# A change to a kernel

A Trainium2 kernel in Tile for eight cores. Each change is traced through the code before it is run; then its result is given, and at the end why.

## The inputs

From the reference program:

~~~python
kernel_name = 'mk_early_fusion_d1_tok_img768_r4_d3c0bb'
~~~

The reference program's inputs, by name, type and shape, before any split over the cores:

~~~text
x: bfloat16 [16, 3, 224, 224]
txt: bfloat16 [16, 128, 192]
L0_tok_W: bfloat16 [192, 768]
L0_tok_b: bfloat16 [192]
L0_tok_class_token: bfloat16 [192]
L0_tok_pos_emb: bfloat16 [197, 192]
L0_attn_sc_token: bfloat16 [1, 196, 192]
L0_attn_W_qkv: bfloat16 [192, 576]
L0_attn_W_proj: bfloat16 [192, 192]
L0_attn_b_proj: bfloat16 [192]
L0_ffn_gate_w: bfloat16 [8, 192]
L0_ffn_w1: bfloat16 [8, 192, 768]
L0_ffn_b1: bfloat16 [8, 768]
L0_ffn_w2: bfloat16 [8, 768, 192]
L0_ffn_b2: bfloat16 [8, 192]
~~~

## The kernel

This version passes the check below.

~~~python
from contextlib import ExitStack, nullcontext
import concourse.bass as bass
from concourse import mybir
from concourse.libnrt import PhysicalAddress, get_dma_mask_from_physical, logical_to_physical_core_id
from concourse.masks import make_identity, make_upper_triangular
BF = mybir.dt.bfloat16
F32 = mybir.dt.float32
AF = mybir.ActivationFunctionType
OP = mybir.AluOpType
AX = mybir.AxisListType
D, H, DH, E, HID = 192, 12, 16, 8, 768
NT = (99, 98, 128)
OFF = (226, 0, 98)
NQ, NK = 325, 521
QT = ((0, 128), (128, 128), (256, 69))
QW = (0, 128, 197)
KT = ((0, 128), (128, 128), (256, 128), (384, 128), (512, 9))
def input_shard_spec():
    return {
        "x": (("core_a", "core_b", "hbm"), None, None, None),
        "txt": (("core_a", "core_b", "hbm"), None, None),
    }
def kernel(tc, ins, outs):
    nc = tc.nc
    out = outs[0][:]
    ins = {n: v[:] for n, v in ins.items()}
    with tc.sbuf_pool(name="const", bufs=1) as cp:
        k = load_inputs(tc, nc, ins, cp)
        mine = [cp.tile([128, 3, D], BF, name="mine%d" % s) for s in range(2)]
        landing = [nc.dram_tensor("landing%d" % s, [8, 325, D], BF)[:] for s in range(2)]
        good = fast(tc, nc, k, mine, cp)
        n_good = nc.values_load(good[:, 0:1], min_val=0, max_val=128)
        for s in range(2):
            gather(tc, nc, out, mine, landing, s)
        with tc.If(n_good < 128, preferred_fallthrough_block=False):
            slow(tc, nc, k, mine, good)
            for s in range(2):
                gather(tc, nc, out, mine, landing, s, split=False)
def gather(tc, nc, out, mine, landing, s, split=True):
    ov = out.rearrange("(r s) n d -> s r n d", s=2)[s]
    eng = [mybir.EngineType.Pool, mybir.EngineType.SP] + ([mybir.EngineType.Activation] if s and split else [])
    m, land = mine[s], landing[s]
    cut = 60
    pieces = ((197, 325), (0, 1 + 2 * cut), (1 + 2 * cut, 197))
    sends = ((2, 0, 128, 0), (0, 0, cut, 1), (0, 98, 99, 1), (0, cut, 98, 2))
    with tc.collective(replica_groups=[list(range(8))], shared_outs=[land], sems=3 if split else 1, alternate_barrier_sems=True) as cc:
        for arm in tc.SwitchCoreId(eng):
            rank, root, masks = place(arm)
            to = land[rank]
            for t, p0, p1, sem in sends:
                if t == 2:
                    dst, src = to[197:325, :], m[:, 2, :]
                elif p0 == 98:
                    dst, src = to[0:1, :], m[98:99, 0, :]
                else:
                    dst = to[1 + 2 * p0:1 + 2 * p1, :].rearrange("(p t) d -> p (t d)", t=2)
                    src = m[p0:p1, 0:2, :].rearrange("p t d -> p (t d)")
                cc.remote_dma(dst, src, remote_sem=cc.sems[sem if split else 0], pid=root.pnc, routing_id=root.rid, dma_engine_mask=masks[rank])
            if rank == 0:
                bits = sum(m.bit_count() for m in masks)
                if not split:
                    cc.wait_inc(cc.sems[0], 4 * bits, acquire=[land])
                    nc.sync.dma_start(out=ov, in_=land)
                for sem, (c0, c1) in enumerate(pieces if split else ()):
                    cc.wait_inc(cc.sems[sem], (2 if sem == 1 else 1) * bits, acquire=[land[:, c0:c1, :]])
                    (nc.scalar if s and sem == 1 else nc.sync).dma_start(out=ov[:, c0:c1], in_=land[:, c0:c1, :])
def place(arm):
    rank = arm.logical % 8
    phys = [logical_to_physical_core_id(arm.logical - rank + r, arm.node_id_4, trn_type="TRN2") for r in range(8)]
    root = PhysicalAddress.from_phys(phys[0])
    return rank, root, [get_dma_mask_from_physical(p, phys[0]) for p in phys]
class K:
    pass
def row(v):
    return v.rearrange("(o d) -> o d", o=1)
def load_inputs(tc, nc, ins, cp):
    k = K()
    k.ins = ins
    x = ins["x"]
    k.x = [cp.tile([96, 14, 224], BF, name="x_sb%d" % b) for b in range(2)]
    def load_x(b, hh, eng):
        for c in range(3):
            src = x[b, c].rearrange("(g q) w -> q g w", q=16)
            eng.dma_start(out=k.x[b][32 * c + hh:32 * c + 32:2, :, 0:216], in_=src[:, :, 8 * hh:8 * hh + 216])
    k.w = cp.tile([96, 2, 768], BF, name="w_sb")
    k.txt = cp.tile([128, 2, D], BF, name="txt")
    nc.sync.dma_start(out=k.w[:], in_=ins["L0_tok_W"].rearrange("(a p) f -> p a f", p=96))
    load_x(0, 0, nc.scalar)
    load_x(0, 1, nc.sync)
    nc.sync.dma_start(out=k.txt[:], in_=ins["txt"].rearrange("b n d -> n b d"))
    k.ident = cp.tile([128, 128], BF, name="ident")
    make_identity(nc, k.ident[:])
    k.bmov = cp.tile([96, D], BF, name="bmov")
    nc.vector.memset(k.bmov[:], 0.0)
    nc.gpsimd.dma_start(out=k.bmov[0:1, :], in_=row(ins["L0_tok_b"]))
    nc.gpsimd.dma_start(out=k.bmov[1:2, :], in_=row(ins["L0_tok_class_token"]))
    k.pos = cp.tile([128, 2, D], BF, name="pos")
    pe = ins["L0_tok_pos_emb"]
    nc.gpsimd.dma_start(out=k.pos[0:98, :, :], in_=pe[1:197, :].rearrange("(p t) d -> p t d", t=2))
    nc.gpsimd.dma_start(out=k.pos[98:99, 0, :], in_=pe[0:1, :])
    k.sc = cp.tile([98, 2, D], BF, name="sc")
    wq = ins["L0_attn_W_qkv"].rearrange("(a p) f -> p a f", p=96)
    k.wqk = cp.tile([96, 2, 4, 128], BF, name="wqk")
    nc.vector.memset(k.wqk[:, :, :, 96:128], 0.0)
    k.wv = cp.tile([96, 2, D], BF, name="wv")
    for a in range(2):
        nc.sync.dma_start(out=k.wqk[:, a, :, 0:96], in_=wq[:, a, 0:2 * D].rearrange("p (i f) -> p i f", f=96))
    nc.sync.dma_start(out=k.sc[:], in_=ins["L0_attn_sc_token"][0].rearrange("(a p) d -> p a d", p=98))
    nc.sync.dma_start(out=k.wv[:], in_=wq[:, :, 2 * D:3 * D])
    k.gw = cp.tile([8, D], BF, name="gw")
    nc.sync.dma_start(out=k.gw[:], in_=ins["L0_ffn_gate_w"])
    load_x(1, 0, nc.sync)
    load_x(1, 1, nc.sync)
    k.wp = cp.tile([97, 2, D], BF, name="wp")
    nc.sync.dma_start(out=k.wp[0:96, :, :], in_=ins["L0_attn_W_proj"].rearrange("(a p) f -> p a f", p=96))
    nc.sync.dma_start(out=k.wp[96:97, 1, :], in_=row(ins["L0_attn_b_proj"]))
    k.w1 = cp.tile([97, E, 2, HID], BF, name="w1")
    k.w2 = cp.tile([128, E, 6, D], BF, name="w2")
    k.b2 = cp.tile([128, D], BF, name="b2")
    nc.vector.memset(k.b2[:], 0.0)
    nc.sync.dma_start(out=k.b2[0:8, :], in_=ins["L0_ffn_b2"])
    nc.sync.dma_start(out=k.w1[96:97, :, 1, :], in_=ins["L0_ffn_b1"].flatten().rearrange("(o e f) -> o e f", o=1, e=E))
    for e in range(0, E, 4):
        nc.sync.dma_start(out=k.w1[0:96, e:e + 4, :, :],
                          in_=ins["L0_ffn_w1"][e:e + 4].rearrange("e (a p) f -> p e a f", p=96))
        nc.sync.dma_start(out=k.w2[:, e:e + 4, :, :],
                          in_=ins["L0_ffn_w2"][e:e + 4].rearrange("e (a p) f -> p e a f", p=128))
    return k
def constants(tc, nc, k, cp):
    k.bst = cp.tile([96, 99], BF, name="bst")
    nc.vector.memset(k.bst[:], 0.0)
    nc.vector.memset(k.bst[0:2, 98:99], 1.0)
    nc.vector.memset(k.bst[0:1, 0:98], 1.0)
    nc.vector.memset(k.bst[0:1, 98:99], 0.0)
    k.hm = cp.tile([128, 6], F32, name="hm")
    nc.vector.reduce_sum(k.hm[:], k.ident[:, 0:96].rearrange("p (j d) -> p j d", d=16), axis=AX.X)
    k.bm = cp.tile([108, H], F32, name="bm")
    nc.vector.reduce_sum(k.bm[:], k.ident[0:108, 0:108].rearrange("p (j d) -> p j d", d=9), axis=AX.X)
    k.neg = cp.tile([128, 3], F32, name="neg")
    nc.vector.memset(k.neg[:], -0.5)
    k.h0 = cp.tile([128, 6, D], F32, name="h0")
    k.h1 = cp.tile([128, 6, D], F32, name="h1")
    k.tri = cp.tile([128, 128], BF, name="tri")
    k.ones = cp.tile([128, 128], BF, name="ones")
    k.iota = cp.tile([128, 128], BF, name="iota")
    k.io = cp.tile([128, 128], F32, name="io")
    k.slot = cp.tile([128, 1], F32, name="slot")
    k.rec = cp.tile([128, 2, 2, 3, 6], F32, name="rec")
    k.pm = cp.tile([128, 2, 3, E], F32, name="pm")
def late_constants(nc, k, mine):
    make_upper_triangular(nc, k.tri[:])
    nc.gpsimd.memset(k.ones[:], 1.0)
    nc.gpsimd.iota(k.io[:], pattern=[[1, 128]], base=1, channel_multiplier=0, allow_small_or_imprecise_dtypes=True)
    nc.gpsimd.tensor_copy(k.iota[:], k.io[:])
    nc.gpsimd.iota(k.slot[:], pattern=[[0, 1]], base=1, channel_multiplier=1, allow_small_or_imprecise_dtypes=True)
    nc.gpsimd.memset(k.rec[:], 1.0)
    nc.gpsimd.memset(k.pm[:], 0.0)
    for s in range(2):
        nc.gpsimd.memset(mine[s][:], 0.0)
def fast(tc, nc, k, mine, cp):
    nc.scalar.preload_act_table_set("natural_log_exp_and_others")
    constants(tc, nc, k, cp)
    with tc.sbuf_pool(name="f_one", bufs=1) as p1, tc.sbuf_pool(name="f_two", bufs=2) as p2, \
            tc.sbuf_pool(name="f_many", bufs=4) as pn, \
            tc.psum_pool(name="f_big", bufs=2) as pb, tc.psum_pool(name="f_acc", bufs=1) as pa, \
            tc.psum_pool(name="f_m", bufs=3) as pm, ExitStack() as ctx:
        f = K()
        f.p1, f.p2, f.pn, f.pb, f.pa, f.pm = p1, p2, pn, pb, pa, pm
        f.mv = {}
        ctx.enter_context(tc.manual_schedule(engines={mybir.EngineType.PE, mybir.EngineType.Activation}))
        f.zero = p1.tile([128, 512], BF, name="zero")
        nc.vector.memset(f.zero[:], 0.0)
        f.rest = pa.tile([128, 512], F32, name="acc")
        busy(nc, f, 8)
        buffers(nc, f)
        weights_T(tc, nc, k, f, cp)
        busy(nc, f, 3)
        for _ in embed(tc, nc, k, f, 0):
            pass
        shared_T(nc, k, f)
        busy(nc, f, 3)
        heads = qkv(tc, nc, k, f, 0)
        next(heads)
        shared_keys(nc, k, f)
        busy(nc, f, 4)
        for _ in range(2):
            next(heads)
        late_constants(nc, k, mine)
        late_buffers(nc, f)
        side, late = Side(), Side()
        heads1 = qkv(tc, nc, k, f, 1)
        side.start(shared_values(nc, k, f), heads, embed(tc, nc, k, f, 1), heads1)
        for s, i in attention(tc, nc, k, f):
            if (s, i) == (0, 22):
                side.drain()
            elif (s, i) == (1, 1):
                side.start(post(tc, nc, k, f, 0))
            elif (s, i) == (1, 3):
                late.start(heads1)
            side.step()
            late.step()
        side.drain()
        side.start(post(tc, nc, k, f, 1))
        for _ in experts(nc, k, f, 0, mine, late=lambda: gates(nc, f, 1)):
            side.step()
        side.drain()
        with tc.high_priority():
            every = shared_range(tc, nc, k, p1, cp)
        for i, _ in enumerate(experts(nc, k, f, 1, mine)):
            if i == 8:
                row = p1.tile([1, 128, 2], F32, name="good_row")
                low = p1.tile([128, 2], F32, name="low")
                with tc.high_priority():
                    nc.vector.tensor_reduce(low[:, 1:2], every[:, :, 0:8], axis=AX.XY, op=OP.min)
                    nc.vector.tensor_reduce(low[:, 0:1], every[:], axis=AX.XY, op=OP.min)
                    nc.sync.dma_start(out=row[:], in_=low[:])
            if i == 13:
                good = cp.tile([1, 2], mybir.dt.int32, name="good")
                total = p1.tile([1, 2], F32, name="total")
                nc.vector.reduce_sum(total[:], row[:].rearrange("o p c -> o c p"), axis=AX.X)
                nc.vector.tensor_copy(good[:], total[:])
    return good
def shared_range(tc, nc, k, p1, cp):
    ok = p1.tile([128, 72 + 48], F32, name="ok")
    o1 = p1.tile([128, 72], F32, name="o1")
    rec = k.rec[:].rearrange("p a b c d -> p (a b c d)")
    nc.vector.tensor_scalar(o1[:], rec, 1e-30, None, OP.is_ge)
    nc.vector.scalar_tensor_tensor(ok[:, 0:72], rec, 1e20, o1[:], OP.is_le, OP.mult)
    nc.vector.tensor_scalar(ok[:, 72:120], k.pm[:].rearrange("p a b c -> p (a b c)"), 128.5, None, OP.is_le)
    okp = p1.tile([128, 2], F32, name="okp")
    nc.vector.tensor_reduce(okp[:, 0:1], ok[:, 0:72], axis=AX.X, op=OP.min)
    nc.vector.tensor_reduce(okp[:, 1:2], ok[:, 72:120], axis=AX.X, op=OP.min)
    mine = cp.tile([128, 16], BF, name="my_good")
    every = cp.tile([128, 8, 16], BF, name="all_good")
    nc.vector.tensor_copy(mine[:].rearrange("p (c f) -> p c f", c=2), okp[:].unsqueeze(2).broadcast_to([128, 2, 8]))
    with tc.collective(replica_groups=[list(range(8))], shared_outs=[every[:]], sems=1) as cc:
        cc.remote_dma_broadcast_einops(every[:], mine[:], remote_sem=cc.sems[0], repeat="R p f -> S p R f")
        cc.wait_inc(cc.sems[0], 16, acquire=[every[:]])
    return every
class Side:
    def __init__(self):
        self.stages, self.wait = [], 0
    def start(self, *stages):
        self.stages, self.wait = list(stages), 0
    def step(self):
        while self.stages and self.wait <= 0:
            self.wait = next(self.stages[0], None)
            if self.wait is None:
                self.stages.pop(0)
                self.wait = 0
        self.wait -= 1
    def drain(self):
        for st in self.stages:
            while next(st, None) is not None:
                pass
        self.stages = []
def buffers(nc, f):
    p1 = f.p1
    f.kT = [p1.tile([128, 2, NK + 7], BF, name="kT%d" % s) for s in range(2)]
    f.qm = [p1.tile([128, H, NQ + 3], BF, name="qm%d" % s) for s in range(2)]
    f.q = [p1.tile([128, 2, NQ + 3], BF, name="q%d" % s) for s in range(2)]
    f.va = [p1.tile([128, 3, H, 17], BF, name="va%d" % s) for s in range(2)]
    f.oT = [p1.tile([97, 2, 384], BF, name="oT%d" % s) for s in range(2)]
    f.xn2 = [p1.tile([128, 3, D + 10], BF, name="xn2%d" % s) for s in range(2)]
    f.g = [p1.tile([128, 3, 128], BF, name="g%d" % s) for s in range(2)]
    f.lg = [p1.tile([128, 3, E], F32, name="lg%d" % s) for s in range(2)]
    f.Ps = [p1.tile([128, 3, E, 128], BF, name="P%d" % s) for s in range(2)]
    f.PT = [p1.tile([128, E, NQ + 3], BF, name="PT%d" % s) for s in range(2)]
    f.pb8 = [p1.tile([128, E, NQ + 3], BF, name="pb8%d" % s) for s in range(2)]
    f.o = [p1.tile([128, 3, D], BF, name="o%d" % s) for s in range(2)]
    f.kl = p1.tile([128, 2, H, 9], BF, name="kl")
    f.vs = p1.tile([128, H, 17], BF, name="vs")
    nc.vector.memset(f.vs[:, :, 16:17], 1.0)
    nc.vector.memset(f.kl[:], 0.0)
    for s in range(2):
        nc.vector.memset(f.va[s][:, :, :, 16:17], 1.0)
def busy(nc, f, n, cols=512):
    for _ in range(n):
        nc.tensor.matmul(f.rest[:, 0:cols], f.zero[:, 0:128], f.zero[:, 0:cols], start=True, stop=True)
def late_buffers(nc, f):
    for s in range(2):
        nc.gpsimd.memset(f.oT[s][96:97, 1, :], 1.0)
        nc.gpsimd.memset(f.xn2[s][:, :, D:D + 10], 1.0)
        nc.gpsimd.memset(f.g[s][:], 0.0)
        nc.gpsimd.memset(f.lg[s][:], 0.0)
def weights_T(tc, nc, k, f, cp):
    k.wT = cp.tile([96, 8, D], BF, name="wT")
    k.gwT = cp.tile([96, 2, 8], BF, name="gwT")
    k.scT = cp.tile([96, 2, 196], BF, name="scT")
    wv = k.w[:].rearrange("e a (q j) -> e j a q", j=8)
    wd = cp.tile([96, 8, 2, 96], BF, name="wd")
    with tc.high_priority():
        for j in range(0, 8, 2):
            nc.vector.tensor_copy(wd[:, j:j + 2, :, :], wv[:, j:j + 2, :, :])
    for j2 in range(2):
        m = f.pm.tile([128, 512], F32, name="m")
        pt = m[:].bitcast(BF)
        for jj in range(4):
            for a in range(2):
                nc.tensor.transpose(pt[0:96, jj * D + a * 96:jj * D + (a + 1) * 96], wd[:, j2 * 4 + jj, a, :], k.ident[0:96, 0:96])
        busy(nc, f, 1)
        with tc.high_priority():
            nc.vector.tensor_copy(k.wT[:, 4 * j2:4 * j2 + 4, :].rearrange("p j d -> p (j d)"), pt[0:96, 0:4 * D])
def shared_T(nc, k, f):
    m = f.pm.tile([128, 512], F32, name="m")
    pc = m[:].bitcast(BF)
    for a in range(2):
        for i in range(2):
            nc.tensor.transpose(pc[0:96, a * 196 + i * 98:a * 196 + (i + 1) * 98], k.sc[:, i, a * 96:(a + 1) * 96], k.ident[0:98, 0:98])
        nc.tensor.transpose(pc[0:96, 400 + a * 8:408 + a * 8], k.gw[:, a * 96:(a + 1) * 96], k.ident[0:8, 0:8])
    nc.scalar.copy(k.scT[:].rearrange("p a d -> p (a d)"), pc[0:96, 0:392])
    nc.scalar.copy(k.gwT[:].rearrange("p a d -> p (a d)"), pc[0:96, 400:416])
def shared_keys(nc, k, f):
    f.vl = f.p1.tile([108, H, 17], BF, name="vl")
    f.xrep = f.p1.tile([96, 2, H, 9], BF, name="xrep")
    for a in range(2):
        nc.gpsimd.tensor_copy(f.xrep[:, a, :, :], k.scT[:, a:a + 1, 187:196].broadcast_to([96, H, 9]))
    for c in range(2):
        m = f.pm.tile([128, 512], F32, name="m")
        for a in range(2):
            nc.tensor.matmul(m[:, 0:196], k.wqk[:, a, 2 + c, :], k.scT[:, a, :], start=a == 0, stop=a == 1)
        nc.scalar.copy(f.kT[0][:, c, NQ:NK], m[:, 0:196])
        nc.gpsimd.tensor_copy(f.kT[1][:, c, NQ:NK], f.kT[0][:, c, NQ:NK])
        nc.gpsimd.tensor_mul(f.kl[:, c, 6 * c:6 * c + 6, :], f.kT[0][:, c:c + 1, 512:NK].broadcast_to([128, 6, 9]),
                             k.hm[:].unsqueeze(2).broadcast_to([128, 6, 9]))
def shared_values(nc, k, f):
    m = f.pm.tile([128, 512], F32, name="m")
    for a in range(2):
        nc.tensor.matmul(m[:, 0:D], k.scT[:, a, 59:187], k.wv[:, a, :], start=a == 0, stop=a == 1)
    nc.vector.tensor_copy(f.vs[:, :, 0:16], m[:, 0:D].rearrange("p (h d) -> p h d", d=16))
    yield 1
    m = f.pm.tile([128, 512], F32, name="m")
    for a in range(2):
        nc.tensor.matmul(m[0:108, 0:D], f.xrep[:, a, :, :].rearrange("p h j -> p (h j)"), k.wv[:, a, :],
                         start=a == 0, stop=a == 1)
    nc.vector.tensor_mul(f.vl[:, :, 0:16], m[0:108, 0:D].rearrange("p (h d) -> p h d", d=16),
                         k.bm[:].unsqueeze(2).broadcast_to([108, H, 16]))
    nc.vector.tensor_copy(f.vl[:, :, 16:17], k.bm[:].unsqueeze(2))
def embed(tc, nc, k, f, s):
    xv = k.x[s][:].rearrange("p g (w j) -> p (g w) j", j=16)[:, :, 0:8].rearrange("p (i t) j -> p j t i", t=2)
    xd = f.p1.tile([96, 8, 2, 98], BF, name="xd%d" % s)
    if s:
        for j in range(0, 8, 2):
            nc.gpsimd.tensor_copy(xd[:, j:j + 2, :, :], xv[:, j:j + 2, :, :])
    else:
        nc.scalar.copy(xd[:, 0:2, :, :], xv[:, 0:2, :, :])
        with tc.high_priority():
            nc.vector.tensor_copy(xd[:, 4:6, :, :], xv[:, 4:6, :, :])
            nc.vector.tensor_copy(xd[:, 6:8, :, :], xv[:, 6:8, :, :])
            nc.vector.tensor_copy(xd[:, 2:4, :, :], xv[:, 2:4, :, :])
    f.mv[s] = mv = f.p1.tile([128, 3, 2], F32, name="mv%d" % s)
    nc.vector.memset(mv[:], 1.0)
    if s == 0:
        nc.scalar.copy(k.h0[:, 2, :], k.txt[:, 0, :])
    else:
        nc.gpsimd.tensor_copy(k.h0[:, 5, :], k.txt[:, 1, :])
    with tc.high_priority():
        stats(nc, f.p2, k.h0, s, 2, mv)
    for t in (1, 0):
        m = f.pm.tile([128, 512], F32, name="m")
        n = NT[t]
        bias = [(k.bst[:, 0:n], k.bmov[:], n)]
        parts = [(xd[:, j, t, :], k.wT[:, j, :], 98) for j in (4, 5, 0, 1, 6, 7, 2, 3)]
        parts = parts + bias if t else bias + parts
        for i, (l, r, rows) in enumerate(parts):
            nc.tensor.matmul(m[0:rows, 0:D], l, r, start=i == 0, stop=i == 8)
            if i in (2, 5):
                yield 1
        with tc.high_priority():
            nc.vector.tensor_add(k.h0[0:n, s * 3 + t, :], m[0:n, 0:D], k.pos[0:n, t, :])
            stats(nc, f.p2, k.h0, s, t, mv)
        yield 1
def transposed(nc, k, f, src, dst, both=False):
    for a in range(2):
        m = f.pm.tile([128, 512], F32, name="m")
        pt = m[:].bitcast(BF)
        for t in range(3):
            n = NT[t]
            nc.tensor.transpose(pt[0:96, OFF[t]:OFF[t] + n], src[0:n, t, a * 96:(a + 1) * 96], k.ident[0:n, 0:n])
        if both and a == 0:
            nc.scalar.copy(dst[0:96, a, 0:NQ], pt[0:96, 0:NQ])
        else:
            nc.vector.tensor_copy(dst[0:96, a, 0:NQ], pt[0:96, 0:NQ])
def qkv(tc, nc, k, f, s):
    xn = f.p2.tile([128, 3, D], BF, name="xn")
    with tc.high_priority():
        y = rstd(nc, f.p2, k.neg, f.mv[s], act=s == 0)
    if s:
        yield 2
    with tc.high_priority() if s == 0 else nullcontext():
        scaled(nc, y, k.h0, s, f.mv[s], xn)
    xT = f.p2.tile([96, 2, 384], BF, name="xT")
    nc.gpsimd.tensor_copy(xT[:, :, NQ:384], k.scT[:, :, 0:59])
    yield 2
    with tc.high_priority():
        transposed(nc, k, f, xn, xT, both=s == 0)
    yield 2
    for c in range(2):
        m = f.pm.tile([128, 512], F32, name="m")
        for a in range(2):
            nc.tensor.matmul(m[:, 0:NQ], k.wqk[:, a, c, :], xT[:, a, 0:NQ], start=a == 0, stop=a == 1)
        if (s, c) == (0, 0):
            nc.scalar.copy(f.q[s][:, c, 0:NQ], m[:, 0:NQ])
        else:
            nc.vector.tensor_copy(f.q[s][:, c, 0:NQ], m[:, 0:NQ])
            yield 1
        m = f.pm.tile([128, 512], F32, name="m")
        for a in range(2):
            nc.tensor.matmul(m[:, 0:NQ], k.wqk[:, a, 2 + c, :], xT[:, a, 0:NQ], start=a == 0, stop=a == 1)
        nc.vector.tensor_copy(f.kT[s][:, c, 0:NQ], m[:, 0:NQ])
        for j in range(6):
            (nc.gpsimd if s and c == 0 and j >= 4 else nc.vector).tensor_scalar_mul(f.qm[s][:, 6 * c + j, 0:NQ], f.q[s][:, c, 0:NQ], k.hm[:, j:j + 1])
        if c == 0:
            for i in range(3):
                m = f.pm.tile([128, 512], F32, name="m")
                for a in range(2):
                    nc.tensor.matmul(m[:, 0:D], xT[:, a, i * 128:(i + 1) * 128], k.wv[:, a, :], start=a == 0, stop=a == 1)
                nc.vector.tensor_copy(f.va[s][:, i, :, 0:16], m[:, 0:D].rearrange("p (h d) -> p h d", d=16))
                if s:
                    yield 1
            if s:
                yield None
        yield 1
def attention(tc, nc, k, f):
    units = []
    for s in range(2):
        units += [(s, g, hp, kt) for g in range(2) for hp in range(3) for kt in range(4)]
        units.insert(25 * s + (8, 10)[s], (s, None, None, None))
    probs, acc = {}, [None]
    pl = [f.p2.tile([108, NQ], BF, name="pl") for s in range(2)]
    def scores(unit):
        s, g, hp, kt = unit
        u = f.pb.tile([128, 2, 512], F32, name="u")
        if g is None:
            for c in range(2):
                nc.tensor.matmul(u[0:108, 0, 0:NQ], f.kl[:, c, :, :].rearrange("p h j -> p (h j)"), f.q[s][:, c, 0:NQ],
                                 start=c == 0, stop=c == 1)
            nc.scalar.activation(pl[s][:], u[0:108, 0, 0:NQ], AF.Exp, scale=0.25)
            return
        for hh in range(2):
            nc.tensor.matmul(u[:, hh, 0:NQ], f.kT[s][:, g, kt * 128:(kt + 1) * 128], f.qm[s][:, 6 * g + 2 * hp + hh, 0:NQ],
                             start=True, stop=True)
        e = f.pn.tile([128, 2, NQ], BF, name="e")
        nc.scalar.activation(e[:], u[:, :, 0:NQ], AF.Exp, scale=0.25)
        probs[unit] = e
    def last_keys(s, g):
        for i, q0 in enumerate(QW):
            nc.tensor.matmul(acc[0][:, i, :, :].rearrange("p h d -> p (h d)"), pl[s][:, q0:q0 + 128],
                             f.vl[:, 6 * g:6 * g + 6, :].rearrange("p h d -> p (h d)"), start=False, stop=False,
                             skip_group_check=True)
    def values(unit):
        s, g, hp, kt = unit
        if g is None:
            last_keys(s, 0)
            return
        new = (hp, kt) == (0, 0)
        if new:
            bank = f.pm.tile([128, 512], F32, name="m") if g else f.pa.tile([128, 512], F32, name="acc")
            acc[0] = bank[:, 0:306].rearrange("p (i h d) -> p i h d", i=3, d=17)
        e = probs.pop(unit)
        for hh in range(2):
            h = 2 * hp + hh
            vv = f.va[s][:, kt, 6 * g + h, :] if kt < 3 else f.vs[:, 6 * g + h, :]
            for i, q0 in enumerate(QW):
                nc.tensor.matmul(acc[0][:, i, h, :], e[:, hh, q0:q0 + 128], vv, start=new and hh == 0 and i == 0,
                                 stop=hp == 2 and kt == 3 and hh == 1, skip_group_check=True)
        if new and g == 1:
            last_keys(s, 1)
        if (hp, kt) == (2, 3):
            with tc.high_priority():
                rec = k.rec[:, s, g, :, :]
                ao = f.p2.tile([128, 3, 6, 17], F32, name="ao")
                nc.vector.tensor_copy(ao[:], acc[0])
                nc.vector.reciprocal(rec, ao[:, :, :, 16])
                nc.vector.tensor_mul(f.o[s][:, :, 96 * g:96 * g + 96].rearrange("p i (h d) -> p i h d", d=16),
                                     ao[:, :, :, 0:16], rec.unsqueeze(3).broadcast_to([128, 3, 6, 16]))
    scores(units[0])
    scores(units[1])
    for i, unit in enumerate(units):
        if i + 2 < len(units):
            scores(units[i + 2])
        values(unit)
        yield divmod(i, 25)
def post(tc, nc, k, f, s):
    oT, xn, g = f.oT[s], f.xn2[s], f.g[s]
    for a in range(2):
        m = f.pm.tile([128, 512], F32, name="m")
        pt = m[:].bitcast(BF)
        for i in range(3):
            nc.tensor.transpose(pt[0:96, i * 128:(i + 1) * 128], f.o[s][:, i, a * 96:(a + 1) * 96], k.ident[:])
        nc.vector.tensor_copy(oT[0:96, a, :], pt[0:96, 0:384])
    yield 2
    for t in range(3):
        i, n = s * 3 + t, NT[t]
        c = OFF[t] if t else OFF[t] + 256 - QW[2]
        m = f.pm.tile([128, 512], F32, name="m")
        for a in range(2):
            r = 96 + a
            nc.tensor.matmul(m[0:n, 0:D], oT[0:r, a, c:c + n], k.wp[0:r, a, :], start=a == 0, stop=a == 1)
        nc.vector.tensor_add(k.h1[0:n, i, :], m[0:n, 0:D], k.h0[0:n, i, :])
    with tc.high_priority() if s == 0 else nullcontext():
        layernorm(nc, f.p2, k.neg, k.h1, s, xn)
    yield 7 if s else 7
    xT = f.p2.tile([96, 2, NQ], BF, name="xT2")
    transposed(nc, k, f, xn, xT)
    yield 2
    pg = f.pm.tile([128, 512], F32, name="m")
    lg = f.lg[s]
    for t in range(3):
        n, c = NT[t], OFF[t]
        for a in range(2):
            nc.tensor.matmul(pg[0:n, t * E:(t + 1) * E], xT[:, a, c:c + n], k.gwT[:, a, :], start=a == 0, stop=a == 1)
    for t in range(3):
        n = NT[t]
        nc.vector.tensor_copy(lg[0:n, t, :], pg[0:n, t * E:(t + 1) * E])
    f.m8 = m8 = f.p2.tile([128, 3, 8], F32, name="m8")
    f.mk = mk = f.p2.tile([128, 3, E], BF, name="mk")
    for t in range(3):
        nc.vector.max(m8[:, t, :], lg[:, t, :])
    nc.vector.tensor_tensor(mk[:], lg[:], m8[:, :, 1:2].broadcast_to([128, 3, E]), OP.is_ge)
    f.ex = f.p2.tile([128, 3, E], F32, name="ex")
    nc.vector.tensor_sub(f.ex[:], lg[:], m8[:, :, 0:1].broadcast_to([128, 3, E]))
    yield 3
    if s == 0:
        gates(nc, f, s)
    pc = f.pm.tile([128, 512], F32, name="m")
    for t in range(3):
        n = NT[t]
        for b in range(t):
            nc.tensor.matmul(pc[0:n, t * E:(t + 1) * E], k.ones[0:NT[b], 0:n], mk[0:NT[b], b, :], start=b == 0, stop=False)
        nc.tensor.matmul(pc[0:n, t * E:(t + 1) * E], k.tri[0:n, 0:n], mk[0:n, t, :], start=t == 0, stop=True)
    pmb = f.p2.tile([128, 3, E], BF, name="pmb")
    for t in range(3):
        n = NT[t]
        nc.vector.tensor_mul(k.pm[0:n, s, t, :], pc[0:n, t * E:(t + 1) * E], mk[0:n, t, :])
    nc.vector.tensor_copy(pmb[:], k.pm[:, s, :, :])
    f.P = P = f.Ps[s]
    for hf in range(2):
        for t in range(3):
            n = NT[t]
            nc.vector.tensor_tensor(P[0:n, t, 4 * hf:4 * hf + 4, :], k.iota[0:n, :].unsqueeze(1).broadcast_to([n, 4, 128]),
                                    pmb[0:n, t, 4 * hf:4 * hf + 4].unsqueeze(2).broadcast_to([n, 4, 128]), OP.is_equal)
    yield 1
    with tc.high_priority():
        slot_to_token(nc, k, f, s, pmb)
    yield 2
    f.xs = f.p2.tile([105, 2, E * 128], BF, name="xs")
    for hf in range(2):
        for a in range(2):
            m = f.pm.tile([128, 512], F32, name="m")
            r = 96 + 9 * a
            for t in range(3):
                n = NT[t]
                nc.tensor.matmul(m[0:r, :], xn[0:n, t, a * 96:a * 96 + r], P[0:n, t, 4 * hf:4 * hf + 4, :].rearrange("p e c -> p (e c)"),
                                 start=t == 0, stop=t == 2)
            if s and a:
                nc.scalar.copy(f.xs[0:r, a, hf * 512:(hf + 1) * 512], m[0:r, :])
            else:
                nc.vector.tensor_copy(f.xs[0:r, a, hf * 512:(hf + 1) * 512], m[0:r, :])
            yield 1 if s else 2
def gates(nc, f, s):
    mk = f.mk
    bc = [128, 3, E]
    ex = f.ex
    sm = f.p2.tile([128, 2, 3], F32, name="sm")
    nc.scalar.activation(ex[:], ex[:], AF.Exp)
    if s:
        nc.scalar.preload_act_table_set("gelu_and_others")
    nc.vector.reduce_sum(sm[:, 0, :], ex[:], axis=AX.X)
    nc.vector.tensor_mul(ex[:], ex[:], mk[:])
    nc.vector.reduce_sum(sm[:, 1, :], ex[:], axis=AX.X)
    nc.vector.scalar_tensor_tensor(sm[:, 0, :], sm[:, 0, :], 1e-9, sm[:, 1, :], OP.mult, OP.add)
    nc.vector.reciprocal(sm[:, 1, :], sm[:, 0, :])
    nc.vector.tensor_mul(f.xn2[s][:, :, D + 1:D + 9], ex[:], sm[:, 1, :].unsqueeze(2).broadcast_to(bc))
    nc.gpsimd.tensor_copy(f.g[s][:, :, 0:E], f.xn2[s][:, :, D + 1:D + 9])
def slot_weights(nc, k, f, s):
    g = f.g[s]
    pw = f.pm.tile([128, 512], F32, name="m")
    for e in range(E):
        nc.tensor.matmul(pw[:, e:e + 1], f.xs[96:105, 1, e * 128:(e + 1) * 128], k.ident[96:105, 97 + e:98 + e], start=True, stop=True)
    f.ws = f.p2.tile([128, E], F32, name="ws")
    nc.vector.tensor_copy(f.ws[:], pw[:, 0:E])
    f.gT = f.p2.tile([128, NQ], BF, name="gT")
    m = f.pm.tile([128, 512], F32, name="m")
    pt = m[:].bitcast(BF)
    for t in range(3):
        n = NT[t]
        nc.tensor.transpose(pt[:, OFF[t]:OFF[t] + n], g[0:n, t, :], k.ident[0:n, 0:n])
    nc.vector.tensor_copy(f.gT[:], pt[:, 0:NQ])
def slot_to_token(nc, k, f, s, pmb):
    m = f.pm.tile([128, 512], F32, name="m")
    pt = m[:].bitcast(BF)
    for t in range(3):
        n = NT[t]
        nc.tensor.transpose(pt[0:E, OFF[t]:OFF[t] + n], pmb[0:n, t, :], k.ident[0:n, 0:n])
    pT = f.p2.tile([E, NQ + 3], BF, name="pT")
    nc.vector.memset(pT[:, NQ:NQ + 3], 0.0)
    nc.vector.tensor_copy(pT[:, 0:NQ], pt[0:E, 0:NQ])
    hop = nc.dram_tensor("positions%d" % s, [E, NQ + 3], BF)[:]
    nc.sync.dma_start(out=hop, in_=pT[:])
    nc.sync.dma_start(out=f.pb8[s][:].rearrange("p e n -> p (e n)"),
                      in_=hop.rearrange("(o e) n -> o (e n)", o=1).broadcast_to([128, E * (NQ + 3)]))
def slots_of(nc, k, f, s, e):
    (nc.vector if s or e > 5 else nc.gpsimd).tensor_scalar(f.PT[s][:, e, :], f.pb8[s][:, e, :], k.slot[:], None, OP.is_equal)
def experts(nc, k, f, s, mine, late=None):
    xs = f.xs
    Y = f.p2.tile([128, E, D], BF, name="Y")
    hid = {}
    def first(e):
        u = f.pb.tile([128, 2, 512], F32, name="u")
        for c in range(6):
            for a in range(2):
                r = 96 + a
                nc.tensor.matmul(u[:, c // 3, (c % 3) * 128:(c % 3) * 128 + 128], k.w1[0:r, e, a, c * 128:(c + 1) * 128],
                                 xs[0:r, a, e * 128:(e + 1) * 128], start=a == 0, stop=a == 1)
        hid[e] = f.p2.tile([128, 2, 384], BF, name="hT")
        nc.scalar.activation(hid[e][:], u[:, :, 0:384], AF.Gelu)
    def combine(t, es, m, c, start):
        n = NT[t]
        if start:
            nc.tensor.matmul(m[0:n, c:c + D], f.gT[:, OFF[t]:OFF[t] + n], k.b2[:], start=c == 0, stop=False, skip_group_check=True)
        for e in es:
            nc.tensor.matmul(m[0:n, c:c + D], f.PT[s][:, e, OFF[t]:OFF[t] + n], Y[:, e, :], start=False, stop=e == E - 1, skip_group_check=True)
    def finish(t, m, c):
        n = NT[t]
        nc.vector.tensor_add(mine[s][0:n, t, :], m[0:n, c:c + D], k.h1[0:n, s * 3 + t, :])
    first(0)
    for e in range(E):
        if e + 1 < E:
            first(e + 1)
        if e == 0:
            slot_weights(nc, k, f, s)
        if s and e == 0:
            both = f.pm.tile([128, 512], F32, name="m")
            last = f.pm.tile([128, 512], F32, name="m")
            sums = ((both, D), (both, 0), (last, 0))
        yield 1
        if s == 0 and e == 6:
            late()
        if s:
            slots_of(nc, k, f, s, e)
        elif e == 0:
            for e2 in range(E):
                slots_of(nc, k, f, s, e2)
        if e == 0:
            ws = f.ws
        hT = hid.pop(e)
        m = (f.pa if s and e % 2 else f.pm).tile([128, 512], F32, name="acc" if s and e % 2 else "m")
        for c in range(6):
            nc.tensor.matmul(m[:, 0:D], hT[:, c // 3, (c % 3) * 128:(c % 3) * 128 + 128], k.w2[:, e, c, :], start=c == 0, stop=c == 5)
        nc.vector.tensor_scalar_mul(Y[:, e, :], m[:, 0:D], ws[:, e:e + 1])
        if s and e > 1:
            for t in (1, 0, 2):
                combine(t, [e - 2], *sums[t], e == 2)
        yield 1
    if s == 0:
        u = f.pb.tile([128, 2, 512], F32, name="u")
        last = f.pa.tile([128, 512], F32, name="acc")
        sums = ((u[:, 0, :], 0), (u[:, 1, :], 0), (last, 0))
    else:
        for t in (2, 1, 0):
            combine(t, [E - 2], *sums[t], False)
    for t in (2, 1, 0) if s else (1, 0, 2):
        combine(t, range(E) if s == 0 else [E - 1], *sums[t], s == 0)
        if s == 0:
            yield 1
    for t in (2, 1, 0):
        finish(t, *sums[t])
def stats(nc, pool, h, s, t, mv):
    st = pool.tile([128, 6], F32, name="st")
    n = NT[t]
    nc.vector.bn_stats(st[0:n, :], h[0:n, 3 * s + t, :])
    nc.vector.bn_aggr(mv[0:n, t, :], st[0:n, :])
def rstd(nc, pool, neg, mv, act=False):
    v = pool.tile([128, 3], F32, name="v_eps")
    y = pool.tile([128, 3], F32, name="rs")
    nc.vector.tensor_scalar_add(v[:], mv[:, :, 1], 1e-5)
    if act:
        nc.scalar.activation(v[:], v[:], AF.Ln)
        nc.scalar.activation(y[:], v[:], AF.Exp, scale=-0.5)
    else:
        nc.gpsimd.tensor_tensor(y[:], v[:], neg[:], OP.pow)
    return y
def scaled(nc, y, h, s, mv, xn):
    for t in range(3):
        n = NT[t]
        nc.vector.tensor_scalar(xn[0:n, t, 0:D], h[0:n, 3 * s + t, :], mv[0:n, t, 0:1], y[0:n, t:t + 1],
                                OP.subtract, OP.mult)
def layernorm(nc, pool, neg, h, s, xn):
    mv = pool.tile([128, 3, 2], F32, name="mv")
    nc.vector.memset(mv[:], 1.0)
    for t in range(3):
        stats(nc, pool, h, s, t, mv)
    scaled(nc, rstd(nc, pool, neg, mv), h, s, mv, xn)
def slow(tc, nc, k, mine, good):
    n_sums = nc.values_load(good[:, 1:2], min_val=0, max_val=128)
    h1 = k.h1
    with tc.If(n_sums < 128):
        with tc.sbuf_pool(name="sa_big", bufs=1) as bp, tc.sbuf_pool(name="sa_work", bufs=2) as wp, \
                tc.psum_pool(name="sa_ps", bufs=1) as ps, tc.psum_pool(name="sa_ps2", bufs=2) as ps2:
            wqk = bp.tile([96, 2, 2, H, 32], BF, name="wqk")
            nc.gpsimd.memset(wqk[:], 0.0)
            for i in range(2):
                for a in range(2):
                    for c in range(2):
                        nc.gpsimd.tensor_copy(wqk[:, a, i, 6 * c:6 * c + 6, 0:16],
                                              k.wqk[:, a, 2 * i + c, 0:96].rearrange("p (h d) -> p h d", d=16))
            for s in range(2):
                slow_attn(tc, nc, k, s, wqk, h1, wp, ps, ps2)
    with tc.sbuf_pool(name="sl_big", bufs=1) as bp, tc.sbuf_pool(name="sl_work", bufs=2) as wp, \
            tc.psum_pool(name="sl_ps2", bufs=2) as ps2:
        xn2T = bp.tile([97, 2, 2 * NQ], BF, name="xn2T")
        nc.vector.memset(xn2T[96:97, 1, :], 1.0)
        gate = bp.tile([128, 6, E], F32, name="gate")
        for s in range(2):
            slow_gates(nc, k, s, h1, xn2T, gate, wp, ps2)
        gb = bp.tile([128, 6, E], BF, name="gb")
        gT = bp.tile([8, 2 * NQ], BF, name="gT")
        acc = bp.tile([128, 6, D], F32, name="acc")
        for i in range(6):
            n, c = NT[i % 3], (i // 3) * NQ + OFF[i % 3]
            nc.vector.tensor_copy(gb[0:n, i, :], gate[0:n, i, :])
            pt = ps2.tile([8, 128], BF, name="pf")
            nc.tensor.transpose(pt[:, 0:n], gb[0:n, i, :], k.ident[0:n, 0:n])
            nc.vector.tensor_copy(gT[:, c:c + n], pt[:, 0:n])
            py = ps2.tile([128, D], F32, name="py")
            nc.tensor.matmul(py[0:n, :], gT[:, c:c + n], k.b2[0:8, :], start=True, stop=True)
            nc.vector.tensor_add(h1[0:n, i, :], py[0:n, :], h1[0:n, i, :])
        for e in range(E):
            hT = wp.tile([128, 6, 2 * NQ], BF, name="hT")
            for f in range(6):
                for s in range(2):
                    pf = ps2.tile([128, NQ], F32, name="pf")
                    for a in range(2):
                        r = 96 + a
                        nc.tensor.matmul(pf[:], k.w1[0:r, e, a, f * 128:(f + 1) * 128],
                                         xn2T[0:r, a, s * NQ:(s + 1) * NQ], start=a == 0, stop=a == 1)
                    nc.scalar.activation(hT[:, f, s * NQ:(s + 1) * NQ], pf[:], AF.Gelu)
            for s in range(2):
                for t in range(3):
                    i, n = s * 3 + t, NT[t]
                    py = ps2.tile([128, D], F32, name="py")
                    c = s * NQ + OFF[t]
                    for f in range(6):
                        nc.tensor.matmul(py[0:n, :], hT[:, f, c:c + n], k.w2[:, e, f, :], start=f == 0, stop=f == 5)
                    prev = h1 if e == 0 else acc
                    nc.vector.scalar_tensor_tensor(acc[0:n, i, :], py[0:n, :], gate[0:n, i, e:e + 1],
                                                   prev[0:n, i, :], OP.mult, OP.add)
        for s in range(2):
            for t in range(3):
                i, n = s * 3 + t, NT[t]
                nc.vector.tensor_copy(mine[s][0:n, t, :], acc[0:n, i, :])
def slow_attn(tc, nc, k, s, wqk, h1, wp, ps, ps2):
    xn = wp.tile([128, 3, D], BF, name="xn")
    layernorm(nc, wp, k.neg, k.h0, s, xn)
    xT = wp.tile([96, 2, NK], BF, name="xT")
    for a in range(2):
        pt = ps2.tile([96, NQ], BF, name="pf")
        for t in range(3):
            n = NT[t]
            nc.tensor.transpose(pt[:, OFF[t]:OFF[t] + n], xn[0:n, t, a * 96:(a + 1) * 96], k.ident[0:n, 0:n])
        nc.vector.tensor_copy(xT[:, a, 0:NQ], pt[:])
    nc.vector.tensor_copy(xT[:, :, NQ:NK], k.scT[:])
    qT = wp.tile([128, 3, NQ], BF, name="qT")
    kT = wp.tile([128, 3, NK], BF, name="kT")
    for g in range(3):
        pq = ps2.tile([128, NQ], F32, name="pf")
        for a in range(2):
            nc.tensor.matmul(pq[:], wqk[:, a, 0, 4 * g:4 * g + 4, :].rearrange("p h d -> p (h d)"), xT[:, a, 0:NQ], start=a == 0, stop=a == 1)
        nc.vector.tensor_copy(qT[:, g, :], pq[:])
        for c0, c1 in ((0, 512), (512, NK)):
            pk = ps2.tile([128, c1 - c0], F32, name="pf")
            for a in range(2):
                nc.tensor.matmul(pk[:], wqk[:, a, 1, 4 * g:4 * g + 4, :].rearrange("p h d -> p (h d)"), xT[:, a, c0:c1], start=a == 0, stop=a == 1)
            nc.vector.tensor_copy(kT[:, g, c0:c1], pk[:])
    v = wp.tile([128, 5, D], BF, name="v")
    for i, (c, n) in enumerate(KT):
        pv = ps2.tile([128, D], F32, name="py")
        for a in range(2):
            nc.tensor.matmul(pv[0:n, :], xT[:, a, c:c + n], k.wv[:, a, :], start=a == 0, stop=a == 1)
        nc.vector.tensor_copy(v[0:n, i, :], pv[0:n, :])
    oT = wp.tile([97, 2, NQ], BF, name="oT")
    nc.vector.memset(oT[96:97, 1, :], 1.0)
    for q0, nq in QT:
        o = wp.tile([128, D], BF, name="o")
        for h in range(H):
            g, j = divmod(h, 4)
            p = slice(32 * j, 32 * j + 32)
            sc = ps.tile([128, 1024], F32, name="sc")
            for c0, c1 in ((0, 512), (512, NK)):
                nc.tensor.matmul(sc[0:nq, c0:c1], qT[p, g, q0:q0 + nq], kT[p, g, c0:c1], start=True, stop=True)
            mx = wp.tile([128, 4], F32, name="mx")
            nc.vector.reduce_max(mx[0:nq, 0:1], sc[0:nq, 0:NK], axis=AX.X)
            nc.vector.tensor_scalar_mul(mx[0:nq, 1:2], mx[0:nq, 0:1], -0.25)
            pr = wp.tile([128, NK], BF, name="pr")
            nc.scalar.activation(pr[0:nq, :], sc[0:nq, 0:NK], AF.Exp, bias=mx[0:nq, 1:2], scale=0.25,
                                 accum_out=mx[0:nq, 2:3])
            nc.vector.reciprocal(mx[0:nq, 3:4], mx[0:nq, 2:3])
            pp = ps.tile([128, 5, 128], BF, name="pp")
            pT = wp.tile([128, 5, 128], BF, name="pT")
            for i, (c, n) in enumerate(KT):
                nc.tensor.transpose(pp[0:n, i, 0:nq], pr[0:nq, c:c + n], k.ident[0:nq, 0:nq])
            nc.vector.tensor_copy(pT[:, 0:4, 0:nq], pp[:, 0:4, 0:nq])
            nc.vector.tensor_copy(pT[0:9, 4, 0:nq], pp[0:9, 4, 0:nq])
            po = ps2.tile([128, D], F32, name="py")
            for i, (c, n) in enumerate(KT):
                nc.tensor.matmul(po[0:nq, 0:16], pT[0:n, i, 0:nq], v[0:n, i, 16 * h:16 * h + 16], start=i == 0, stop=i == 4)
            nc.vector.tensor_scalar_mul(o[0:nq, 16 * h:16 * h + 16], po[0:nq, 0:16], mx[0:nq, 3:4])
        for a in range(2):
            pt = ps2.tile([96, 128], BF, name="pf")
            nc.tensor.transpose(pt[:, 0:nq], o[0:nq, a * 96:(a + 1) * 96], k.ident[0:nq, 0:nq])
            nc.vector.tensor_copy(oT[0:96, a, q0:q0 + nq], pt[:, 0:nq])
    for t in range(3):
        i, n = s * 3 + t, NT[t]
        pp2 = ps2.tile([128, D], F32, name="py")
        for a in range(2):
            r = 96 + a
            nc.tensor.matmul(pp2[0:n, :], oT[0:r, a, OFF[t]:OFF[t] + n], k.wp[0:r, a, :], start=a == 0, stop=a == 1)
        nc.vector.tensor_add(h1[0:n, i, :], pp2[0:n, :], k.h0[0:n, i, :])
def slow_gates(nc, k, s, h1, xn2T, gate, wp, ps2):
    xn2 = wp.tile([128, 3, D], BF, name="xn2")
    layernorm(nc, wp, k.neg, h1, s, xn2)
    for a in range(2):
        pt = ps2.tile([96, NQ], BF, name="pf")
        for t in range(3):
            n = NT[t]
            nc.tensor.transpose(pt[:, OFF[t]:OFF[t] + n], xn2[0:n, t, a * 96:(a + 1) * 96], k.ident[0:n, 0:n])
        nc.vector.tensor_copy(xn2T[0:96, a, s * NQ:(s + 1) * NQ], pt[:])
    for t in range(3):
        n = NT[t]
        pg = ps2.tile([128, E], F32, name="py")
        c = s * NQ + OFF[t]
        for a in range(2):
            nc.tensor.matmul(pg[0:n, :], xn2T[0:96, a, c:c + n], k.gwT[:, a, :], start=a == 0, stop=a == 1)
        gating(nc, wp, pg, n, gate[:, s * 3 + t, :])
def gating(nc, wp, pg, n, g):
    lg = wp.tile([128, E], F32, name="lg")
    m8 = wp.tile([128, 8], F32, name="m8")
    ex = wp.tile([128, E], F32, name="ex")
    mk = wp.tile([128, E], F32, name="mk")
    sm = wp.tile([128, 4], F32, name="sm")
    nc.vector.tensor_copy(lg[0:n, :], pg[0:n, :])
    nc.vector.max(m8[0:n, :], lg[0:n, :])
    nc.vector.tensor_scalar(ex[0:n, :], lg[0:n, :], m8[0:n, 0:1], None, OP.subtract)
    nc.scalar.activation(ex[0:n, :], ex[0:n, :], AF.Exp, accum_out=sm[0:n, 0:1])
    nc.vector.tensor_scalar(mk[0:n, :], lg[0:n, :], m8[0:n, 1:2], None, OP.is_ge)
    nc.vector.tensor_mul(ex[0:n, :], ex[0:n, :], mk[0:n, :])
    nc.vector.reduce_sum(sm[0:n, 1:2], ex[0:n, :], axis=AX.X)
    nc.vector.scalar_tensor_tensor(sm[0:n, 2:3], sm[0:n, 0:1], 1e-9, sm[0:n, 1:2], OP.mult, OP.add)
    nc.vector.reciprocal(sm[0:n, 3:4], sm[0:n, 2:3])
    nc.vector.tensor_scalar_mul(g[0:n, :], ex[0:n, :], sm[0:n, 3:4])
~~~

## The check

Each version is built for the chip and then run in the instruction-level simulator with its race detector on. The run must end, and the outputs must be finite and agree with the reference within bounds. A version can fail by a data race, a semaphore race, a deadlock, NaN or inf, wrong values, a read of memory that it has not written, or a refusal by the build. The simulator fills memory that was never written with NaN and refuses most reads of bytes that still belong to an earlier tile. Tile gives a tile its slot at its first write; tiles of one tag take their slots in the order in which the code first writes them, while other ready work may be reordered; a deadlock over slots is found when the kernel is built.

## Change 1, to the kernel above

~~~diff
--- before.py
+++ after.py
@@ -538,7 +538,7 @@
     for hf in range(2):
         for t in range(3):
             n = NT[t]
-            nc.vector.tensor_tensor(P[0:n, t, 4 * hf:4 * hf + 4, :], k.iota[0:n, :].unsqueeze(1).broadcast_to([n, 4, 128]),
+            (nc.gpsimd if hf and t else nc.vector).tensor_tensor(P[0:n, t, 4 * hf:4 * hf + 4, :], k.iota[0:n, :].unsqueeze(1).broadcast_to([n, 4, 128]),
                                     pmb[0:n, t, 4 * hf:4 * hf + 4].unsqueeze(2).broadcast_to([n, 4, 128]), OP.is_equal)
     yield 1
     with tc.high_priority():
@@ -553,7 +553,7 @@
                 n = NT[t]
                 nc.tensor.matmul(m[0:r, :], xn[0:n, t, a * 96:a * 96 + r], P[0:n, t, 4 * hf:4 * hf + 4, :].rearrange("p e c -> p (e c)"),
                                  start=t == 0, stop=t == 2)
-            if s and a:
+            if a:
                 nc.scalar.copy(f.xs[0:r, a, hf * 512:(hf + 1) * 512], m[0:r, :])
             else:
                 nc.vector.tensor_copy(f.xs[0:r, a, hf * 512:(hf + 1) * 512], m[0:r, :])
~~~

### Trace

1. Hunks.
   - Hunk 1, in `post`: the one-hot build of `P` goes to GpSimd when `hf` is 1 and `t` is 1 or 2, otherwise it stays on Vector. It touches `f.Ps[s]`, `k.iota` and `pmb`.
   - Hunk 2, in `post`: the PSUM evacuation of `m` into `f.xs` goes to Scalar for `a == 1` in both samples, where before it did so only for `s == 1`. It touches tag "m" (`f.pm`, 3 slots) and tag "xs" (2 slots). No shape, tag, `yield` or semaphore expression is altered.

2. Hunk 1 by hand. With hf=0, t=0,1,2 run on Vector and write `P[0:n, t, 0:4, :]`. With hf=1, t=0 has n=99 and stays on Vector; t=1 has n=98 and t=2 has n=128, both on GpSimd, writing `P[0:n, t, 4:8, :]`, 512 bf16 elements per partition. The six regions are disjoint. All are in SBUF: `Ps` from `p1`, `iota` from `cp`, `pmb` from `f.p2`. Does GpSimd touch PSUM here? `pc` is read only by the Vector `tensor_mul` into `k.pm`, so the PSUM ban on GpSimd is not met.

3. Is the operation legal there? Both inputs and the output are bf16, starting at partition 0, with 3-D patterns and zero steps in the inputs. The kernel already uses GpSimd for a two-tensor product with broadcast inputs (`f.kl`), for `tensor_tensor` with `OP.pow`, and for `OP.is_equal` in `slots_of`. The Trainium skill does not list which comparison operators GpSimd's two-tensor form takes, so a small doubt remains. Values are 0 or 1, exact in fp32 and bf16.

4. Who writes the inputs? `late_constants` writes `k.io`, then `nc.gpsimd.tensor_copy(k.iota[:], k.io[:])`, all 128 partitions, traced before attention starts. `nc.vector.tensor_copy(pmb[:], k.pm[:, s, :, :])` fills all of `pmb`; rows past n come from the zero memset of `k.pm`. The new instructions read rows 0..n only. Vector to GpSimd on `pmb`, and GpSimd to TensorE on `P`, are tracked tile accesses for which Tile generates waits.

5. Neighbours on GpSimd: could stale partitions pass between Q7 cores? The GPSIMD page warns of this where a core reads partitions another core wrote in the preceding Pool instruction. Here partition p of `P` needs partition p of `iota` and `pmb` only, so each core stays within its own 16 partitions. The following `slots_of` calls read `pb8` and write `PT`, neither shared with `P`. The shared port with Vector delays an instruction and changes no bytes.

6. Readers of `P`: the matmul for hf=1 reads `P[0:n, t, 4:8, :]` for t=0,1,2 with n=99, 98, 128, exactly what Vector and GpSimd wrote. `f.Ps` has one buffer per sample, so sample 1 cannot overwrite sample 0. No unwritten row is contracted.

7. Hunk 2 by hand. For s=0 the trips are (hf,a) = (0,0) Vector, (0,1) Scalar, (1,0) Vector, (1,1) Scalar. For a=1, r=105: Scalar reads `m[0:105, :]`, one 2 KiB bank in fp32, after the t=2 matmul, and writes bf16 columns hf*512 to hf*512+512 of `xs`. The three matmuls wrote all 105 rows and 512 columns. A PSUM read and an SBUF write are legal for Scalar. `first(e)` and `slot_weights` read `xs` rows 0:105 of a=1 after these copies. Copy is in every activation set, per the ScalarE page, so the exponentials around it keep their table.

8. Can Scalar's fixed order close a cycle? PE and Activation follow code order. In a trip, `scores(units[i + 2])` issues its matmuls and Exp first, then `values(unit)`, then `side.step()` issues the copy. The copy waits for matmuls already earlier on PE, which wait for `P` and `xn`; GpSimd's `P` waits for `pmb`, from a `pc` matmul earlier still. None waits for a later Exp.

9. Slots: does the copy hold an "m" slot longer in code order? It stands where the Vector copy stood, as the tile's last reader. At g=1 the attention bank holds one "m" slot and two rotate; a later "m" write waits on this copy. Ahead of it on Scalar, where a unit i+2 remains, is the Exp of unit i+2, whose "e" slot (4 buffers) is freed by `values(units[i-2])`, already issued on PE. The wait chain runs backwards in code, so no deadlock is made.

10. Bank collision: Scalar reads one "m" bank while PE fills others; two live tiles never share a bank, and the reuse wait covers the copy. For s=1 the Scalar path is textually identical; its GpSimd `P` overlaps `experts(..., 0, ...)`, which uses `PT` and not `P`.

11. Nothing found leads to a failure. The riskiest new access is GpSimd's write of `P[.., 4:8, :]` before the xs matmul, closed by the tracked dependence on `f.Ps[s]`. The residual doubt is the operator on GpSimd. The forecast is that the version passes.

Verdict before the run: it passes the check (chance of passing: 88 in 100).

### Result

The version was refused by the build.

~~~text
AssertionError: tensor_tensor on nc.gpsimd: is_equal with in0 dt.bfloat16, in1 dt.bfloat16 and out dt.bfloat16 has no Pool-engine datapath: with a floating-point out the Pool engine runs only pow, or add, subtract and mult on floating-point inputs (neuron-cc: NCC_IBIR766 "the Pool engine only supports pow/add/subtract/mult for float TensorTensor", or NCC_IXCG966 / NCC_IXCG083 when in0 is a 32- or 64-bit integer); use nc.vector.tensor_tensor
~~~

## Trying a fix

Step 3 left this open and misjudged it. The message names `tensor_tensor` `is_equal`, with in0, in1 and out all bf16, as having no Pool datapath. Those are `k.iota`, `pmb` and `P` in hunk 1, and `slots_of` uses `tensor_scalar`, so it was no precedent. A repair that keeps this work on GpSimd needs an accepted GpSimd form.

~~~diff
--- before.py
+++ after.py
@@ -539,6 +539,10 @@
         for t in range(3):
             n = NT[t]
-            (nc.gpsimd if hf and t else nc.vector).tensor_tensor(P[0:n, t, 4 * hf:4 * hf + 4, :], k.iota[0:n, :].unsqueeze(1).broadcast_to([n, 4, 128]),
-                                    pmb[0:n, t, 4 * hf:4 * hf + 4].unsqueeze(2).broadcast_to([n, 4, 128]), OP.is_equal)
+            if hf and t:
+                for e in range(4, E):
+                    nc.gpsimd.tensor_scalar(P[0:n, t, e, :], k.iota[0:n, :], k.pm[0:n, s, t, e:e + 1], None, OP.is_equal)
+            else:
+                nc.vector.tensor_tensor(P[0:n, t, 4 * hf:4 * hf + 4, :], k.iota[0:n, :].unsqueeze(1).broadcast_to([n, 4, 128]),
+                                        pmb[0:n, t, 4 * hf:4 * hf + 4].unsqueeze(2).broadcast_to([n, 4, 128]), OP.is_equal)
     yield 1
     with tc.high_priority():
~~~

The new form matches `slots_of` on GpSimd: bf16 input, fp32 `[n, 1]` scalar, bf16 output, `OP.is_equal`. Experts 4 to 7 cover the same columns for `t` 1 and 2. `k.pm` holds the counts unrounded, and bf16 is exact up to 128, so the matches are unchanged. The cost is eight GpSimd instructions per sample instead of two, with no new tile. Hunk 2 could still hide a scheduling fault, but its waits run backwards in code order. Chance of passing: 91 in 100.

The patched version passed the check.

The pass confirms that the per-expert `tensor_scalar` form builds, that `P` still gives right values, and that the Scalar copies run with it; the version was not run on a chip, and hunk 2 was never tested alone. The patch cures the fault and adds no order. Nothing of the change is given up, but eight GpSimd instructions per sample replace two. No other GpSimd `tensor_tensor` compares.

## Why change 1 failed

The rule comes from the build's message: with a floating-point output, the two-tensor form on the Pool engine runs only pow, or add, subtract and mult on floating-point inputs. Before the change this comparison was always issued from `nc.vector`, so the rule never applied to it. `post` runs for both samples, which makes four such calls; one is enough for the refusal.

On a chip. The build refuses this version, so no program exists and nothing reaches a chip.

The trace in hindsight. Step 3 went wrong. It asked the right question, then answered it with three calls that do not match: `f.kl` is made by `tensor_mul`, `rstd` uses `OP.pow`, and `slots_of` uses another instruction form. The only comparing `tensor_tensor` calls of the passing kernel, for `mk` and `P`, are on `nc.vector`. Separating operator from form would have shown that the new pair had no precedent in the printed code, and that gap called for a chance below 88. Step 11 then kept it as a residual doubt and ranked a tracked dependence as the riskiest point.

Step 9 is slightly imprecise, but its conclusion holds. With four "e" buffers the slot taken by unit i+2 is that of unit i-2, except close after a `g is None` unit, which takes no "e" slot; there it is that of unit i-3, whose `values` call is issued earlier still. This does not bear on the refusal. The patched version keeps the Scalar copies of hunk 2 and passes, which agrees with steps 7 to 10.

To carry over. When an instruction moves to GpSimd, check the operator, instruction form and dtypes together: a `tensor_tensor` with a floating-point output there is limited to pow, or add, subtract and mult on floating-point inputs, and an `is_equal` accepted in `tensor_scalar` is no evidence for `tensor_tensor`.
